# A change to a kernel

A Trainium2 kernel in raw Bass. Each change is traced through the code before it is run; then its result is given, and at the end why.

## The inputs

The reference program's inputs, by name, type and shape:

~~~text
x: float32 [1250, 768]
src: int32 [41250]
dst: int32 [41250]
L0_gnn_W: float32 [768, 768]
L0_gnn_b: float32 [768]
L1_gnn_W1: float32 [768, 1024]
L1_gnn_a_src1: float32 [4, 256]
L1_gnn_a_dst1: float32 [4, 256]
L1_gnn_b1: float32 [1024]
L1_gnn_g1: float32 [1024]
L1_gnn_be1: float32 [1024]
L1_gnn_Wr1: float32 [768, 1024]
L1_gnn_br1: float32 [1024]
L1_gnn_W2: float32 [1024, 768]
L1_gnn_a_src2: float32 [1, 768]
L1_gnn_a_dst2: float32 [1, 768]
L1_gnn_b2: float32 [768]
L1_gnn_g2: float32 [768]
L1_gnn_be2: float32 [768]
L1_gnn_Wr2: float32 [1024, 768]
L1_gnn_br2: float32 [768]
~~~

## The kernel

This version passes the check below. Parts that the changes do not touch are left out, as marked.

~~~python
from contextlib import ExitStack
import concourse.bass as bass
from concourse import mybir
P = 128
N = 1250
T = -(-N // P)
NP = T * P
LAST = N - (T - 1) * P
E = 41250
ET = -(-E // P)
D = 768
KD = D // P
H, HID = 4, 256
HC = H * HID
KH = HC // P
HS = HID + 2
XS = D + 2
WSCALE = 64.0
LN_EPS = 1e-5
SOFTMAX_EPS = 1e-16
SLOPE = 0.2
NEG_BIG = -3e38
WD = 16
NB = NP // WD
SUBS = P // WD
G = 6
GP = G // 2
KSLOTS, CSLOTS = 4, 3
ETP = -(-ET // G) * G
IOTAS = 8
TAIL = 1
PACK = 10
W_LAG = 2
HELD = 5
FETCH_LAG = 4
HS_FIRST = 3
def pieces_until(b):
    return max(0, min(b + 1 - W_LAG, KD)) if b < SUBS else KD + (b + 1 - SUBS) * ((T - 1) * KD - HELD) // (NB - SUBS)
def done_block(t):
    return next(b for b in range(NB) if pieces_until(b) >= (t + 1) * KD)
FETCH = {done_block(t) + 2: t + 2 for t in range(T - 2)}
G_SHIFT = 18
G_INVERSE = -(-2 ** G_SHIFT // G)
EG = -(-ET // P)
KS = 2 * NP
PAD_DST = 2000
RANGE_BIG = 1024.0
F16_EXACT = 2048
C1 = 5
W1C = C1 * P
PSLOTS = 5
ESLOTS = 6
LEAD = 2
EVICT_AT, SUMS_AT, SCALE_AT = 4, 5, 8
NORM_AT = {9: 0, 18: 1}
TR_AT = {11: 0, 20: 1}
H1_AT = {15: 0, 26: 1}
W2_AT = (17, 21, 23, 27, 30, 33, 36, 38)
DOT_AT = {12: 4, 20: 5, 28: 6, 36: 7}
EARLY_DOTS = KH - len(DOT_AT)
EARLY = len(NORM_AT)
LAYER2 = ["tr2", "x0", "tr3", "x1", "x2", "tr4", "x3", "tr5", "x4", "tr6", "r0", "x5", "tr7", "r1", "tr8", "x6", "tr9", "x7", "x8", "x9"]
AHEAD_R = 2
WR1_AT = {5: (0,), 6: (1, 2), 7: (3,), 8: (4, 5)}
C2 = 2
W2C = C1 * P
HALVES = T // C1
E2SLOTS, F2SLOTS = 4, 2
AHEAD = 2
PAIRS = 3
R2_AFTER = {1: 5, 4: 6, 7: 7, 10: 8, 13: 9}
ATT_BANKS = [[(ch * C1 + j) % 8 for j in range(C1)] for ch in range(H)]
ATT_BANKS += [[(4 + ch * C1 + j) % 6 for j in range(C1)] for ch in range(H)]
def bank_reader(ch, j):
    users = [c * C1 + i for c in range(ch) for i in range(C1) if ATT_BANKS[c][i] == ATT_BANKS[ch][j]]
    return banks_read(users[-1] // C1, users[-1] % C1 + 1) if users else 0
def banks_read(ch, n):
    return ch * 2 * C1 + n
def bank_runs(ch):
    starts = [j for j in range(C1) if j == 0 or ATT_BANKS[ch][j] != ATT_BANKS[ch][j - 1] + 1] + [C1]
    return list(zip(starts, starts[1:]))
KB = 1024
def gnn_program(nc, x, src, dst, W0, b0, W1, a_src1, a_dst1, b1, g1, be1, Wr1, br1,
                W2, a_src2, a_dst2, b2, g2, be2, Wr2, br2, out):
    dt = mybir.dt
    f32, f16, bf16, i32, i16, u16 = dt.float32, dt.float16, dt.bfloat16, dt.int32, dt.int16, dt.uint16
    ALU, AX, ACT = mybir.AluOpType, mybir.AxisListType, mybir.ActivationFunctionType
    ds = bass.ds
    bytes_of = {f32: 4, i32: 4, f16: 2, bf16: 2, i16: 2, u16: 2}
    with ExitStack() as ctx:
        def sem(name):
            return ctx.enter_context(nc.semaphore(name))
        ARENA = 207 * KB
        arena = ctx.enter_context(nc.sbuf_tensor("arena", [P, ARENA // 4], f32))
        psum = ctx.enter_context(nc.psum_tensor("psum", [P, 8 * 512], f32))
        def at(byte, shape, dtype, parts=P):
            n = 1
            for s in shape:
                n *= s
            size = n * bytes_of[dtype]
            assert byte % 4 == 0 and byte + size <= ARENA, (byte, shape)
            v = arena[0:parts, byte // 4:byte // 4 + -(-size // 4)]
            if dtype != f32:
                v = v.bitcast(dtype)
            v = v[:, 0:n]
            if len(shape) == 2:
                v = v.rearrange("p (a b) -> p a b", a=shape[0])
# ... lines 108 to 111 left out
        def small(shape, dtype, parts=P):
            nonlocal pos
            v = at(pos, shape, dtype, parts)
            n = 1
            for s in shape:
                n *= s
            pos += -(-n * bytes_of[dtype] // 4) * 4
            return v
        ident = small([P], f32)
        SELF = (T - 1) * WD
# ... lines 122 to 150 left out
        w2a_lo = small([KH, 2], f16)
        ssum = small([C1], f32)
        rsum = small([C1], f32)
        n_groups = small([NB], i32, 1)
        thr = small([2], f32, NB)
# ... lines 156 to 158 left out
        assert pos <= 4 * KB, pos
        par_rows = at(4 * KB, [4, HC], f32)
        CT = at(20 * KB, [T, NP], u16)
        assert T * NP * 2 == 25 * KB
# ... lines 163 to 170 left out
        packed = at(late_pos + 4 * ETP, [NB], i32, 1)
        assert 4 * ETP + 4 * NB <= 16 * 10 * T + 8 * C1
        RING = G * (T * WD + P) * 2
        ring_key = [at(4 * KB + i * RING, [GP, T * WD, 2], f16) for i in range(KSLOTS)]
        ring_lo = [at(4 * KB + i * RING + G * T * WD * 2, [GP, P, 2], f16) for i in range(KSLOTS)]
        lo_io = at(125 * KB + 512, [P, 2], i16)
        KEY_IO = 4 * T * WD
        key_io = [at((17 * KB + 512 if j < SUBS // 2 else 92 * KB + 512 - SUBS // 2 * KEY_IO) + j * KEY_IO, [T * WD, 2], i16)
                  for j in range(SUBS)]
        assert KSLOTS * RING <= 13 * KB + 512 and SUBS // 2 * KEY_IO <= 2 * KB + 512
# ... lines 181 to 196 left out
        range_t, range_at, groups, g_tiles, g_latest, odd, first_up = [
            at(30 * KB + KB * i, [2 * NB if i == 0 else NB], i32, 1) for i in range(7)]
        wst0 = [at((70 + 3 * i) * KB, [D], f32) for i in range(KD)]
        c_hi = at(45 * KB, [T, NP], f16)
# ... lines 201 to 223 left out
        ee = [at(79 * KB + 2560 * i, [W1C], f32) for i in range(ESLOTS)]
        att = [at((b + 4 * j) * KB, [HC], f32) for b in (95, 126) for j in range(C1)]
        r_ld = [at(115 * KB, [HC], f32), at(119 * KB, [HC], f32)]
        h1t_hi = [at((b + 2 * j) * KB, [KH, P], f16) for b in (146, 95) for j in range(C1)]
        h1t_lo = [at((b + 2 * j) * KB, [KH, P], f16) for b in (156, 105) for j in range(C1)]
        uv_row = [[at(b * KB + 2560 * i, [W1C], f32) for i in range(2)] for b in (180, 166)]
# ... lines 230 to 262 left out
        y2 = [at(95 * KB + 3 * KB * i, [D], f32) for i in range(2)]
        y3 = [at(101 * KB + 3 * KB * i, [D], f32) for i in range(2)]
        r2_ld = [at(107 * KB, [D], f32), at(110 * KB, [D], f32)]
        def bank(i, n=512, parts=P):
            return psum[0:parts, 512 * i:512 * i + n]
# ... lines 268 to 279 left out
        p_att2 = [psum[:, 2048 * i:2048 * i + 2048].rearrange("p (j n) -> p j n", j=C2) for i in range(2)]
        x1_d = nc.dram_tensor("x1_scratch", [T, P, D], f32).ap()
        r1_d = nc.dram_tensor("r1_scratch", [T, P, HC], f32).ap()
        r2_d = nc.dram_tensor("r2_scratch", [T, P, D], f32).ap()
        neg_d = nc.dram_tensor("neg_scratch", [P, T * NP], bf16).ap()
        as_d = nc.dram_tensor("as_scratch", [8 * NP], f32).ap()
        uv_d = nc.dram_tensor("uv_scratch", [8 * NP], f32).ap()
        def everywhere(row):
            return row.rearrange("(a n) -> a n", a=1).to_broadcast([P, row.shape[0]])
        S = {n: sem(n) for n in """
# ... lines 290 to 308 left out
            def steps_done(new=0):
                nonlocal here
                here += new
                return here + before
            def enter_loop(i, steps):
                nonlocal before
                outside = (here, before)
                before = before + i * steps
                return outside
            def leave_loop(outside, rounds, steps):
                nonlocal here, before
                assert here - outside[0] == steps, (here - outside[0], steps)
                here, before = outside[0] + rounds * steps, outside[1]
# ... lines 322 to 326 left out
        W_ROWS = [(W0, KD), (W1, KD), (Wr1, KD), (W2, KH), (Wr2, KH)]
        W_FIRST = [sum(k for _, k in W_ROWS[:i]) for i in range(5)]
        W_STAGE = [wst0, wst1, wstr1, wst2, wstr2]
        W_PARTS = [[[hi[:, k, :] for k in range(kn)], [lo[:, k, :] for k in range(kn)]]
                   for hi, lo, kn in ((w0_hi, w0_lo, KD), (w1_hi, w1_lo, KD), (wr1_hi, wr1_lo, KD))] + [
                       [[w2[k][:, m, 0:D] for k in range(KH)] for m in range(2)], [wr2_hi, wr2_lo]]
        PRODUCTS = [(step[0], int(step[-1])) for step in LAYER2 if step[0] != "t"] + [("r", t) for t in range(AHEAD_R, T)]
# ... lines 334 to 338 left out
        def _(sp):
# ... lines 340 to 346 left out
            def weights(i, ks=None):
                for k in ks if ks is not None else range(W_ROWS[i][1]):
                    q = W_FIRST[i] + k
                    slots = len(W_STAGE[i])
                    before = q - (slots if k >= slots else 6)
                    if before >= 0:
                        sp.wait_ge(S["w_hi"], before + 1)
                        sp.wait_ge(S["w_lo"], before + 1)
                    sp.dma_start(W_STAGE[i][k % slots], W_ROWS[i][0][k * P:(k + 1) * P, :]).then_inc(S[f"w_in{q % 6}"], 16)
# ... lines 356 to 373 left out
            def dot_row(k):
                if k >= EARLY_DOTS:
                    sp.wait_ge(S["w2a_ok"], k - 1)
                sp.dma_start(W2_DOTS[k][0], W2[k * P:(k + 1) * P, :]).then_inc(S[f"w2a_in{k % 2}"], 16)
# ... lines 378 to 385 left out
            def rows(c, h):
                sp.wait_ge(S["uv_free"], c * H + h + 1)
                for part in range(2):
                    sp.dma_start(uv_row[h % 2][part],
                                 everywhere(uv_d[(part * H + h) * NP + c * W1C:(part * H + h) * NP + (c + 1) * W1C])).then_inc(S[f"uvr{h % 2}"], 16)
            for t in range(T):
                if t == T - 2:
# ... lines 393 to 408 left out
            def residual(t):
                if t >= 2:
                    sp.wait_ge(S["h1_ok"], t - 1)
                sp.dma_start(r_ld[t % 2], r1_d[t]).then_inc(S[f"r_in{t % 2}"], 16)
# ... lines 413 to 425 left out
            for name, row, slot in (("par_br2", br2, 3), ("par_be2", be2, 2)):
                sp.dma_start(par_rows[:, slot, 0:D], everywhere(row)).then_inc(S[name], 16)
            sp.dma_start(r_early, x1_d[0]).then_inc(S["xb_in0"], 16)
            rows(1, 1)
# ... lines 430 to 446 left out
            def r2_store(t):
                sp.wait_ge(S["r2_sb"], t + 1)
                sp.dma_start(r2_d[t], r_early if t < AHEAD_R else r2_st[t % 2]).then_inc(S[f"r2_out{t % 2}"], 16)
            r2_store(0)
            sp.wait_ge(S["r2_out0"], 16)
# ... lines 452 to 480 left out
        def _(pool):
# ... lines 482 to 505 left out
            def param(name, row, slot, n=HC):
                pool.dma_start(par_rows[:, slot, 0:n], everywhere(row)).then_inc(S[name], 16)
            flat = "h c -> (h c)"
            pool.wait_ge(S["blk_done"], NB)
# ... lines 510 to 522 left out
            pool.wait_ge(S["br1_ok"], 2)
            pool.tensor_scalar(par_rows[0:2, 3, :], par_rows[0:2, 3, :], WSCALE, None, ALU.mult).then_inc(S["br1_ok"], 1)
            pool.wait_ge(S["br1_ok"], 3)
            pool.wait_ge(S["x1_ok"], T)
# ... lines 527 to 532 left out
            pool.wait_ge(S["x1_out"], 16 * T)
            pool.tensor_copy(br1_parts, par_rows[0:2, 3, :]).then_inc(S["br1_ok"], 1)
            pool.wait_ge(S["br1_ok"], 4)
            for i in range(2):
                cols = slice(i * HC // 2, (i + 1) * HC // 2)
                pool.tensor_scalar(br1_less, br1_parts[:, cols], not_first[0:2], None, ALU.mult).then_inc(S["br1_ok"], 1)
                pool.wait_ge(S["br1_ok"], 5 + 2 * i)
                pool.tensor_tensor(br1_parts[:, cols], br1_less, par_rows[0:2, 3, cols], ALU.add).then_inc(S["br1_ok"], 1)
                pool.wait_ge(S["br1_ok"], 6 + 2 * i)
            param("par_a2s", a_src2.rearrange(flat), 3, D)
# ... lines 543 to 559 left out
            pool.sem_inc(S["ln2_rstd"], 1)
            def root(n, js):
                pool.wait_ge(S["ln2_var"], n + 1)
                pool.wait_ge(S["ln2_rstd"], n + 1)
                pool.tensor_tensor(rstd2[:, js], veps2[:, js], half[:, js], ALU.pow).then_inc(S["ln2_rstd"], 1)
            with pool.Fori(0, PAIRS) as c:
                root(c * 2, slice(0, C2))
# ... lines 567 to 571 left out
        def _(pe):
# ... lines 573 to 583 left out
            def transposes(t):
                pe.wait_ge(S[f"x_in{t}"], 16)
                if t >= 2:
                    pe.wait_ge(S["h_read"], t - 1)
                else:
                    pe.wait_ge(S["ident_ok"], 4)
                for k in range(KD):
                    last = pe.transpose(p_out[t % 2][:, k * P:(k + 1) * P], x_sb[:, t, k * P:(k + 1) * P], ident)
                last.then_inc(S["x_tr"], 1)
            def less_high(t):
                pe.wait_ge(S["xt_hi_ok"], t + 1)
                for a, b in ((0, 4), (4, KD)):
                    for k in range(a, b):
                        pe.matmul(p_out[t % 2][:, k * P:(k + 1) * P], x_sb[:, t, k * P:(k + 1) * P], ident,
                                  start=(k == a), stop=False, is_transpose=True)
                    last = pe.matmul(p_out[t % 2][:, a * P:b * P], less_h, xt_hi[:, a:b, t * P:(t + 1) * P], start=False, stop=True)
                last.then_inc(S["x_tr"], 1)
# ... lines 601 to 609 left out
            def product(o, lhs, rhs, t, kn, width, ks=None, begun=False):
                for k in ks or range(kn):
                    for n, part in enumerate(lhs):
                        for m, w in enumerate(rhs[:2 - n]):
                            for a in range(0, width, 512):
                                b = min(a + 512, width)
                                ins = pe.matmul(o[:, a:b], part[:, k, ds(t * P, P)], w[:, k, a:b],
                                                start=(not begun and k == 0 and n == 0 and m == 0), stop=(k == kn - 1 and n == 1))
                return ins
            NODE_PARTS = {"hh": (xt_hi, w0_hi), "lh": (xt_lo, w0_hi), "hl": (xt_hi, w0_lo)}
            BEGUN = {0: ("hh", "lh"), 1: ("hh",)}
            def node_parts(t, k, names, counted=False):
                for name in names:
                    part, w = NODE_PARTS[name]
                    for a, b in ((0, 512), (512, D)):
                        last = pe.matmul(p_out[t % 2][:, a:b], part[:, k, t * P:(t + 1) * P], w[:, k, a:b],
                                         start=(k == 0 and name == "hh"), stop=(k == KD - 1 and name == "hl"))
                        if counted:
                            last.then_inc(S["blk_done"], 1)
                            counted = False
                return last
# ... lines 631 to 635 left out
            def project_nodes(t, k, counted=False):
                if t == 0:
                    pe.wait_ge(S["w_lo"], k + 1)
                if k == 0:
                    pe.wait_ge(S["xt_lo_ok"], t + 1)
                last = node_parts(t, k, [name for name in NODE_PARTS if name not in BEGUN.get(t, ())], counted)
                if k == KD - 1:
                    last.then_inc(S["h_done"], 1)
# ... lines 644 to 663 left out
            def degrees(t):
                for n, made in ((0, "blk_free"), (1, "clo_ok")):
                    pe.wait_ge(S[made], t + 1 if n else (t + 1) * SUBS)
                    for k in range(T):
                        c = c_lo[:, t, k, :] if n else c_hi[:, k, t * P:(t + 1) * P]
                        last = pe.matmul(p_deg[:, n * T + t:n * T + t + 1], c, ones_h[:, 0:1], start=(k == 0), stop=(k == T - 1))
                last.then_inc(S["deg_done"], 1)
# ... lines 671 to 699 left out
            with pe.Fori(0, T // 2) as i:
                for par in range(2):
                    t = i * 2 + par
                    pe.wait_ge(S["gcn_read"], t + 1)
                    def aggregate(counts, k, low=False):
                        for n, part in enumerate((hs_hi, hs_lo)):
                            for a, b in ((0, 512), (512, D)):
                                ins = pe.matmul(p_out[par][:, a:b], counts, part[:, k, a:b],
                                                start=(not low and k == 0 and n == 0),
                                                stop=(not low and k == T - 1 and n == 1))
                        return ins
# ... lines 711 to 721 left out
            def slot_read(t, last):
                if last and last[0] == "neg":
                    pe.wait_ge(S["neg_ok"], last[1] + 1)
                elif last:
                    pe.wait_ge(S["x1t_lo_ok"], last[1] + 3)
            used = [None, None]
            for what, t, *k in X1_ORDER:
# ... lines 729 to 735 left out
                elif what == "neg":
# ... lines 737 to 740 left out
                    used[t % 2] = (what, t)
                elif what == "part":
                    if k[0] == 0:
                        if t == 0:
# ... lines 745 to 757 left out
            for t in range(T):
                o = p_x[t % 2]
                if t < 2:
                    pe.wait_ge(S["xl_read"], T + 1 + t)
                else:
                    pe.wait_ge(S["r1_read"], t - 1)
                for a in (0, 512):
# ... lines 765 to 775 left out
            def product2(o, t, rhs, ks=range(KH), width=D):
                for k in ks:
                    for n, part in enumerate((h1t_hi[t], h1t_lo[t])):
                        for m, w in enumerate(rhs[:2 - n]):
                            for a, b in ((0, 512), (512, width)):
                                ins = pe.matmul(o[:, a:b], part[:, k, :], w[k][:, a:b],
                                                start=(k == 0 and n == 0 and m == 0), stop=(k == KH - 1 and n == 1))
                return ins
            def xl2_tile(t):
                pe.wait_ge(S["h1t_lo_ok"], t + 1)
                product2(p_x[X2_SLOT[t]], t, W2_WIDE, range(KH), XS).then_inc(S["xl2_done"], 1)
            def h1_transposes(t):
                pe.wait_ge(S["h1_ok"], t + 1)
                if t:
                    pe.wait_ge(S["h1t_lo_ok"], t)
                for k in range(KH):
                    last = pe.transpose(p_h[:, k * P:(k + 1) * P], att[t][:, k * P:(k + 1) * P], ident)
                last.then_inc(S["h1_tr"], 1)
            def attend1(n):
                ch, k = n // T, n % T
                pe.wait_ge(S["pf_ok"], n + 1)
                for j in range(C1):
                    if k == 0 and bank_reader(ch, j):
                        pe.wait_ge(S["att_read"], bank_reader(ch, j))
                    elif ch == 0 and k == 0 and j in (2, 4):
                        pe.wait_ge(S["r1_read"], T - 2 + j // 2)
                    last = pe.matmul(p_att[:, ATT_BANKS[ch][j], 0:HID + 1], pf[n % PSLOTS][:, j * P:(j + 1) * P],
                                     xl[ch % H][:, k, 0:HID + 1], start=(k == 0), stop=(k == T - 1))
                last.then_inc(S["p_free"], 1)
# ... lines 805 to 810 left out
            def rows_of(column, tiles, o):
                for i, t in enumerate(tiles):
                    last = pe.matmul(o[:, i * P:(i + 1) * P], column[:, t:t + 1].to_broadcast([P, P]), ident, start=True, stop=True)
                return last
            def r2_first(t):
                product2(p_x[R2_SLOT[t]], t, W_PARTS[4], range(KH // 2))
            def r2_second(t):
                product2(p_x[R2_SLOT[t]], t, W_PARTS[4], range(KH // 2, KH)).then_inc(S["r2_done"], 1)
            def slot_free(i):
                if i < 2:
                    pe.wait_ge(S["att_read"], banks_read(2 * H - 1, C1 - 2 * (1 - i)))
                else:
                    what, t = PRODUCTS[i - 2]
                    pe.wait_ge(S["xl2_lo_ok" if what == "x" else "r2_sb"], t + 1)
            pe.wait_ge(S["w_lo"], W_FIRST[4])
            pe.wait_ge(S["w2x_ok"], 4)
            for step in LAYER2:
                t = int(step[-1])
                if step[:-1] == "tr":
                    h1_transposes(t)
                else:
                    slot_free(PRODUCTS.index((step[0], t)))
                    if step[0] == "x":
                        xl2_tile(t)
                    else:
                        pe.wait_ge(S["w_lo"], W_FIRST[4] + KH)
                        r2_first(t)
                        r2_second(t)
            for t in range(AHEAD_R, T):
                slot_free(PRODUCTS.index(("r", t)))
                r2_first(t)
                if t == AHEAD_R:
                    pe.wait_ge(S["as2_ok"], 1)
                    rows_of(asd[:, 0, :], range(8), p_as2[0])
                    rows_of(asd[:, 0, :], range(8, T), p_as2[1]).then_inc(S["as2_rows"], 1)
                elif t in UV2_AT:
                    half = UV2_AT.index(t)
                    pe.wait_ge(S["uv2_ok"], 1)
                    if half:
                        pe.wait_ge(S["uvr2"], 2)
                    for part in range(2):
                        last = rows_of(uv[:, part, :], range(half * C1, (half + 1) * C1), p_row2[part])
                    last.then_inc(S["uv2_rows"], 1)
                r2_second(t)
            pe.wait_ge(S["xl2_ones"], 1)
            pe.wait_ge(S["uvr2"], 2 * HALVES)
            for t in range(T):
                c, j = t // C2, t % C2
                if t in (1, 2):
                    pe.wait_ge(S["r2_sb"], T - 2 + t)
                if c >= 2:
                    pe.wait_ge(S["att2_read"], c - 1)
                for part in (((512, D), (0, 512)) if t == T - 1 else (None,)):
                    for k in range(T):
                        n = t // C1 * T + k
                        if t % C1 == 0:
                            pe.wait_ge(S["pl2_ok"], n + 1)
                        for m, (p, xl2, ones) in enumerate(((pp_hi, xl2_hi, 1), (pp_hi, xl2_lo, 0), (pp_lo, xl2_hi, 1))):
                            for a, b in ((part,) if part else ((0, 512), (512, D))):
                                b += ones if b == D else 0
                                last = pe.matmul(p_att2[c % 2][:, j, a:b], p[n][:, t % C1 * P:(t % C1 + 1) * P], xl2[:, k, a:b],
                                                 start=(k == 0 and m == 0), stop=(k == T - 1 and m == 2))
                    last.then_inc(S["att2_done"], 1)
        @block.scalar
        def _(act):
            def cast(out_, in_, signal, scale=1.0):
                act.activation(out_, in_, ACT.Copy, scale=scale).then_inc(signal, 1)
            def weights(i, ks=None):
                for k in ks if ks is not None else range(W_ROWS[i][1]):
                    q = W_FIRST[i] + k
                    act.wait_ge(S[f"w_in{q % 6}"], 16 * (q // 6 + 1))
                    cast(W_PARTS[i][0][k], W_STAGE[i][k % len(W_STAGE[i])], S["w_hi"], WSCALE)
            def xt_high(t):
                act.wait_ge(S["x_tr"], t + 1 if t < 2 else t + 3)
                cast(xt_hi[:, :, t * P:(t + 1) * P], p_out[t % 2].rearrange("p (k n) -> p k n", k=KD), S["xt_hi_ok"])
            def xt_rest(t):
                act.wait_ge(S["x_tr"], t + 3)
                cast(xt_lo[:, :, t * P:(t + 1) * P], p_out[t % 2].rearrange("p (k n) -> p k n", k=KD), S["xt_lo_ok"])
            def node_evict(t):
                act.wait_ge(S["h_done"], t + 1)
                cast(h_sb[:, t, :], p_out[t % 2], S["h_read"], 1 / WSCALE)
            xt_high(0)
            xt_high(1)
            weights(0, [0])
            xt_rest(0)
            weights(0, [1])
            xt_rest(1)
            weights(0, range(2, KD))
            for b in range(NB):
                t, j = b // SUBS, b % SUBS
                act.wait_ge(S["blk_done"], b + 1)
                for m, signal in ((CT, "ct_ok"), (c_hi, "blk_free")):
                    cast(m[:, :, b * WD:(b + 1) * WD], p_c[b % CSLOTS].rearrange("p (k j) -> p k j", k=T), S[signal])
                if b in FETCH:
                    xt_high(FETCH[b])
                for n in range(T - 1):
                    if done_block(n) == b:
# ... lines 908 to 923 left out
            def r1_evict(t):
                act.wait_ge(S["r1_done"], t + 1)
                if t >= 2:
                    act.wait_ge(S[f"r1_out{t % 2}"], 16 * (t // 2))
                cast(r_st[t % 2], p_x[t % 2], S["r1_read"], 1 / WSCALE)
# ... lines 929 to 931 left out
            def xl2_high(t):
                act.wait_ge(S["xl2_done"], t + 1)
                cast(xl2_hi[:, t, 0:D], p_x[X2_SLOT[t]][:, 0:D], S["xl2_hi_ok"], 1 / WSCALE)
            def h1_high(t):
                act.wait_ge(S["h1_tr"], t + 1)
                cast(h1t_hi[t], p_h.rearrange("p (k n) -> p k n", k=KH), S["h1t_hi_ok"])
            def evict(ch):
                act.wait_ge(S["p_free"], (ch + 1) * T)
                for a, b in bank_runs(ch):
                    first = ATT_BANKS[ch][a]
                    act.activation(ssum[:, a:b], p_att[:, first:first + b - a, HID:HID + 1].rearrange("p j n -> p (j n)"), ACT.Copy)
                for j in range(C1):
                    cast(att[ch // H * C1 + j][:, ch % H * HID:(ch % H + 1) * HID], p_att[:, ATT_BANKS[ch][j], 0:HID], S["att_read"])
            def scale(ch):
                act.wait_ge(S["rsum_ok"], ch + 1)
                act.wait_ge(S["att_read"], banks_read(ch, C1))
                for j in range(C1):
                    part = att[ch // H * C1 + j][:, ch % H * HID:(ch % H + 1) * HID]
                    act.activation(part, part, ACT.Copy, scale=rsum[:, j:j + 1]).then_inc(S["att_read"], 1)
            def exps(n):
                ch, k, s = n // T, n % T, n % ESLOTS
                if k == EVICT_AT and ch:
                    evict(ch - 1)
                if k == SCALE_AT and ch:
                    scale(ch - 1)
                act.wait_ge(S["larger_ok"], n + 1)
                act.activation(ee[s], ee[s], ACT.Exp, bias=as_s[:, ch % H, k:k + 1]).then_inc(S["ex_ok"], 1)
# ... lines 959 to 963 left out
            for n in range(H * T):
                if n in W2_AT:
# ... lines 966 to 968 left out
                    if k == KH - 1:
                        act.wait_ge(S["w2a_split"], 2)
                        for m, part in enumerate((w2a_hi, w2a_lo)):
                            cast(w2_rows[:, :, m, D:XS], part[:, 0:KH - 1, :], S["w2x_ok"])
                            cast(w2_last[:, m, D:XS], part[:, KH - 1, :], S["w2x_ok"])
                if n in H1_AT:
                    h1_high(H1_AT[n])
# ... lines 976 to 1002 left out
            def shift_rows(half):
                act.wait_ge(S["uv2_rows"], half + 1)
                for part, row in enumerate((u2_row, v2_row)):
                    cast(row[:, half * W2C:(half + 1) * W2C], p_row2[part], S["uvr2"])
            def exps2(n):
                half, k = n // T, n % T
                if k == 0:
                    act.wait_ge(S["uvr2"], 2 * (half + 1))
                if n >= E2SLOTS:
                    act.wait_ge(S["pl2_ok"], n - E2SLOTS + 1)
                if n >= F2SLOTS:
                    act.wait_ge(S["g2_ok"], n - F2SLOTS + 1)
                for e, row, a in ((ee1[n % E2SLOTS], u2_row, asd), (ee2[n % F2SLOTS], v2_row, as_s)):
                    act.activation(e, row[:, half * W2C:(half + 1) * W2C], ACT.Exp, bias=a[:, 0, k:k + 1]).then_inc(S["ex2_ok"], 1)
            def high2(n):
                if n == T:
                    act.wait_ge(S["r2_done"], C1)
                elif n == T + 8:
                    act.wait_ge(S["r2_done"], T)
                act.wait_ge(S["pf2_ok"], n + 1)
                cast(pp_hi[n], ee1[n % E2SLOTS], S["ph2_ok"])
# ... lines 1024 to 1034 left out
        def _(dve):
            steps_done, enter_loop, leave_loop = step_count()
            def weights(i, ks=None):
                for k in ks if ks is not None else range(W_ROWS[i][1]):
                    q = W_FIRST[i] + k
                    dve.wait_ge(S[f"w_in{q % 6}"], 16 * (q // 6 + 1))
                    dve.wait_ge(S["w_hi"], q + 1)
                    dve.scalar_tensor_tensor(W_PARTS[i][1][k], W_STAGE[i][k % len(W_STAGE[i])], WSCALE, W_PARTS[i][0][k],
                                             ALU.mult, ALU.subtract).then_inc(S["w_lo"], 1)
# ... lines 1044 to 1051 left out
            dve.tensor_copy(lo_f, lo_i).then_inc(S["keys_prep"], 1)
            dve.tensor_reduce(tmm[:, 0, :], dst_f, axis=AX.X, op=ALU.min).then_inc(S["keys_prep"], 1)
            dve.tensor_reduce(tmm[:, 1, :], dst_f, axis=AX.X, op=ALU.max).then_inc(S["keys_prep"], 1)
            dve.wait_ge(S["iotas"], 1)
# ... lines 1056 to 1075 left out
            dve.wait_ge(S["dve"], steps_done(1))
            dve.tensor_reduce(span[:, 0:1], r_c, axis=AX.X, op=ALU.min).then_inc(S["dve"], 1)
            dve.wait_ge(S["dve"], steps_done(1))
            dve.tensor_reduce(span[:, 1:2], r_d, axis=AX.X, op=ALU.max).then_inc(S["dve"], 1)
# ... lines 1080 to 1085 left out
            dve.wait_ge(S["dve"], steps_done(1))
            dve.tensor_tensor(span[:, 0:1], span[:, 0:1], endm1, ALU.min).then_inc(S["ranges_f"], 1)
            dve.wait_ge(S["ranges_t"], 1)
            dve.tensor_copy(range_t, p_rng).then_inc(S["dve"], 1)
# ... lines 1090 to 1101 left out
            steps_done(1)
            dve.tensor_tensor(first_t, first_t, g_latest, ALU.min).then_inc(S["dve"], 1)
            dve.wait_ge(S["dve"], steps_done(1))
            dve.tensor_scalar(odd, first_t, 1, None, ALU.bitwise_and).then_inc(S["dve"], 1)
# ... lines 1106 to 1111 left out
            def xt_low(t):
                dve.wait_ge(S["xt_hi_ok"], t + 1)
                cols = slice(t * P, (t + 1) * P)
                dve.tensor_tensor(xt_lo[:, :, cols], p_out[t % 2].rearrange("p (k n) -> p k n", k=KD), xt_hi[:, :, cols],
                                  ALU.subtract).then_inc(S["xt_lo_ok"], 1)
# ... lines 1117 to 1127 left out
                    def pairs(v, width):
                        return v[:, ds(g, G)].rearrange("p (a c) -> p a c", c=2).unsqueeze(2).to_broadcast([P, GP, width, 2])
# ... lines 1130 to 1134 left out
            def low_counts(t):
                dve.wait_ge(S["blk_free"], (t + 1) * SUBS)
                cols = slice(t * P, (t + 1) * P)
                dve.tensor_tensor(c_lo[:, t], CT[:, :, cols], c_hi[:, :, cols], ALU.subtract).then_inc(S["clo_ok"], 1)
# ... lines 1139 to 1169 left out
            def moments(y, width, signal):
                for m in range(2):
                    ins = dve.bn_stats(stats[:, m, :], y[:, m * width // 2:(m + 1) * width // 2])
                ins.then_inc(S["dve"], 1)
                dve.wait_ge(S["dve"], steps_done(1))
                dve.bn_aggr(mv, stats.rearrange("p a b -> p (a b)")).then_inc(S["dve"], 1)
                dve.wait_ge(S["dve"], steps_done(1))
                dve.tensor_scalar(veps, mv[:, 1:2], LN_EPS, None, ALU.add).then_inc(signal, 1)
            def x1t_low(t):
                dve.wait_ge(S["x1t_hi_ok"], t + 1)
                dve.tensor_tensor(x1t_lo[:, :, t * P:(t + 1) * P], p_tr[t % 2].rearrange("p (k n) -> p k n", k=KD),
                                  x1t_hi[:, :, t * P:(t + 1) * P], ALU.subtract).then_inc(S["x1t_lo_ok"], 1)
            dve.wait_ge(S["par_b0"], 16)
            for t in range(T):
# ... lines 1184 to 1186 left out
                dve.wait_ge(S["gcn_read"], t + 3)
                dve.tensor_tensor(y, y, par_rows[:, 2, 0:D], ALU.add).then_inc(S["dve"], 1)
                if t == T - 1:
                    x1t_low(0)
# ... lines 1191 to 1197 left out
            def mask(t):
                dve.wait_ge(S["neg_tr"], t + 1)
                dve.tensor_scalar(neg[:, t, :], p_neg[t % 2], 0.0, NEG_BIG, ALU.is_equal, ALU.mult).then_inc(S["neg_ok"], 1)
            def max_as(row, col, t, out_, mask):
                dve.wait_ge(S["dve"], steps_done() - 1)
                dve.tensor_tensor_reduce(out=out_, in0=mask, in1=row, scale=1.0, scalar=NEG_BIG,
                                         op0=ALU.add, op1=ALU.max, accum_out=mx[:, col, t:t + 1]).then_inc(S["dve"], 1)
                steps_done(1)
            def project(t, heads, width, psum_, junk_, rows=(0, 1)):
                if t:
                    dve.wait_ge(S["dve"], steps_done())
                for j in range(2 * heads):
                    a = slice(j % heads * width, (j % heads + 1) * width)
                    ins = dve.tensor_tensor_reduce(out=junk_[:, j, :], in0=psum_[:, a], in1=par_rows[:, rows[j // heads], a], scale=1.0,
                                                   scalar=0.0, op0=ALU.mult, op1=ALU.add, accum_out=asd_w[:, j, t:t + 1])
                ins.then_inc(S["dve"], 1)
                steps_done(1)
            dve.wait_ge(S["par_a1s"], 16)
            dve.wait_ge(S["par_a1d"], 16)
            def xl_evict(t):
                for i, pair in enumerate(xl_pairs):
                    cols = slice(2 * i * HID, 2 * (i + 1) * HID)
                    ins = dve.scalar_tensor_tensor(pair[:, :, t, 0:HID], p_x[t % 2][:, cols].rearrange("p (h n) -> p h n", h=2), 1 / WSCALE,
                                                   par_rows[:, 2, cols].rearrange("p (h n) -> p h n", h=2), ALU.mult, ALU.add)
                ins.then_inc(S["xl_read"], 1)
# ... lines 1223 to 1245 left out
            def w2_dot(k):
                dve.wait_ge(S[f"w2a_in{k % 2}"], 16 * (k // 2 + 1))
                if k:
                    dve.wait_ge(S["w2a_ok"], k)
                for j, row in enumerate((3, 2)):
                    ins = dve.tensor_tensor_reduce(out=W2_DOTS[k][1], in0=W2_DOTS[k][0], in1=par_rows[:, row, 0:D], scale=1.0, scalar=0.0,
                                                   op0=ALU.mult, op1=ALU.add, accum_out=asd_w[:, j, k:k + 1])
                    if j == 0:
                        ins.then_inc(S["dve"], 1)
                        dve.wait_ge(S["dve"], steps_done(1))
                ins.then_inc(S["w2a_ok"], 1)
# ... lines 1257 to 1265 left out
            def shifts(heads, signal):
                ad, z, m = asd[:, heads:2 * heads, :], zz[:, 0:heads, :], mm[:, 0:heads, :]
                dve.tensor_tensor(z, mx[:, 0:heads, :], ad, ALU.add).then_inc(S["dve"], 1)
                dve.wait_ge(S["dve"], steps_done(1))
                dve.scalar_tensor_tensor(m, z, SLOPE, z, ALU.mult, ALU.max).then_inc(S["dve"], 1)
                dve.wait_ge(S["dve"], steps_done(1))
                dve.tensor_tensor(uv[:, 0:heads, :], ad, m, ALU.subtract).then_inc(S["dve"], 1)
                dve.wait_ge(S["dve"], steps_done(1))
                dve.scalar_tensor_tensor(uv[:, heads:2 * heads, :], ad, SLOPE, m, ALU.mult, ALU.subtract).then_inc(signal, 1)
# ... lines 1275 to 1283 left out
            def w2_dots_split():
                dots = asd_w[:, 0:2, 0:KH].rearrange("p j k -> p k j")
                dve.wait_ge(S["w2a_ok"], KH)
                dve.tensor_scalar(w2a_hi, dots, WSCALE, None, ALU.mult).then_inc(S["w2a_split"], 1)
                dve.wait_ge(S["w2a_split"], 1)
                dve.scalar_tensor_tensor(w2a_lo, dots, WSCALE, w2a_hi, ALU.mult, ALU.subtract).then_inc(S["w2a_split"], 1)
            def xl2_low(t):
                p = p_x[X2_SLOT[t]]
                dve.wait_ge(S["xl2_hi_ok"], t + 1)
                dve.tensor_scalar(asd[:, 0:2, t:t + 1].rearrange("p j a -> p (j a)"), p[:, D:XS], 1 / WSCALE, None, ALU.mult).then_inc(S["dve"], 1)
                steps_done(1)
                dve.scalar_tensor_tensor(xl2_lo[:, t, 0:D], p[:, 0:D], 1 / WSCALE, xl2_hi[:, t, 0:D],
                                         ALU.mult, ALU.subtract).then_inc(S["xl2_lo_ok"], 1)
            def sums(ch):
                dve.wait_ge(S["att_read"], banks_read(ch, C1))
                dve.tensor_scalar(ssum, ssum, SOFTMAX_EPS, None, ALU.add).then_inc(S["dve"], 1)
                dve.wait_ge(S["dve"], steps_done(1))
                dve.reciprocal(rsum, ssum).then_inc(S["rsum_ok"], 1)
            def larger(n):
                ch, k, s = n // T, n % T, n % ESLOTS
                if k == 0:
                    dve.wait_ge(S[f"uvr{ch % 2}"], (ch // 2 + 1) * 32)
                if n >= ESLOTS:
                    dve.wait_ge(S["pf_ok"], n - ESLOTS + 1)
                u_row, v_row = uv_row[ch % 2]
                dve.scalar_tensor_tensor(ee[s], u_row, asd[:, ch % H, k:k + 1], v_row, ALU.add, ALU.max).then_inc(S["larger_ok"], 1)
                if k == T - 1:
                    dve.wait_ge(S["larger_ok"], n + 1)
                    dve.sem_inc(S["uv_free"], 1)
            def make_weights(n):
                ch, k, s = n // T, n % T, n % ESLOTS
                if n + LEAD < 2 * H * T:
                    larger(n + LEAD)
                if k == SUMS_AT and ch:
                    sums(ch - 1)
                if n >= PSLOTS:
                    dve.wait_ge(S["p_free"], n - PSLOTS + 1)
                dve.wait_ge(S["ex_ok"], n + 1)
                dve.scalar_tensor_tensor(pf[n % PSLOTS], ee[s], 1.0, CT[:, k, ds(ch // H * W1C, W1C)],
                                         ALU.min, ALU.mult).then_inc(S["pf_ok"], 1)
            def norm_start(t):
                y = att[t]
                dve.wait_ge(S["att_read"], banks_read(t // C1 * H + H - 1, C1 + t % C1 + 1))
                moments(y, HC, S["ln_var"])
                dve.scalar_tensor_tensor(y, y, mv[:, 0:1], par_rows[:, 1, :], ALU.subtract, ALU.mult).then_inc(S["dve"], 1)
                steps_done(1)
            def norm_end(t):
                y = att[t]
                dve.wait_ge(S["ln_rstd"], t + 2)
                dve.wait_ge(S["dve"], steps_done())
                dve.scalar_tensor_tensor(y, y, rstd, par_rows[:, 0, :], ALU.mult, ALU.add).then_inc(S["dve"], 1)
                dve.wait_ge(S["dve"], steps_done(1))
                dve.wait_ge(S[f"r_in{t % 2}"], (t // 2 + 1) * 16)
                dve.scalar_tensor_tensor(y, y, 0.0, r_ld[t % 2], ALU.max, ALU.add).then_inc(S["h1_ok"], 1)
            def h1_low(t):
                dve.wait_ge(S["h1t_hi_ok"], t + 1)
                dve.tensor_tensor(h1t_lo[t], p_h.rearrange("p (k n) -> p k n", k=KH), h1t_hi[t], ALU.subtract).then_inc(S["h1t_lo_ok"], 1)
# ... lines 1341 to 1360 left out
            def xb_sum(t):
                xb = r_early if t < AHEAD_R else xb_ld[t % 2]
                dve.wait_ge(S[f"xb_in{t % 2}"], 16 * (t // 2 + 1))
                dve.tensor_tensor(xb, xb, par_rows[:, 3, 0:D], ALU.add).then_inc(S["dve"], 1)
                dve.wait_ge(S["dve"], steps_done(1))
            def r2_evict(t):
                dve.wait_ge(S["r2_done"], t + 1)
                if t >= 2:
                    dve.wait_ge(S[f"r2_out{t % 2}"], 16 * (t // 2))
                to, xb = (r_early, r_early) if t < AHEAD_R else (r2_st[t % 2], xb_ld[t % 2])
                dve.scalar_tensor_tensor(to, p_x[R2_SLOT[t]][:, 0:D], 1 / WSCALE, xb, ALU.mult, ALU.add).then_inc(S["r2_sb"], 1)
            norm_start(2)
            norm_end(2)
# ... lines 1374 to 1395 left out
            dve.wait_ge(S["par_be2"], 16)
            dve.tensor_tensor(par_rows[:, 3, 0:D], par_rows[:, 3, 0:D], par_rows[:, 2, 0:D], ALU.add).then_inc(S["dve"], 1)
            steps_done(1)
            norm_start(7)
# ... lines 1400 to 1423 left out
            dve.wait_ge(S["dve"], steps_done(1))
            dve.wait_ge(S["asr2"], 16 + 2)
            def max2(first, end):
                for i in range(first, end):
                    dve.wait_ge(S[f"x_in{i}"], 32)
                    max_as(as2_row, 0, i, junk2[i % 2], neg2[i])
            max2(0, 4)
            r2_evict(2)
            xb_sum(3)
            max2(4, 8)
            r2_evict(3)
            xb_sum(4)
            max2(8, T)
            dve.wait_ge(S["dve"], steps_done())
            shifts(1, S["uv2_ok"])
            r2_evict(4)
            xb_sum(5)
            def low2(n):
                dve.wait_ge(S["ph2_ok"], n + 1)
                dve.tensor_tensor(pp_lo[n], ee1[n % E2SLOTS], pp_hi[n], ALU.subtract).then_inc(S["pl2_ok"], 1)
            for n in range(HALVES * T):
                half, k, e = n // T, n % T, ee1[n % E2SLOTS]
                dve.wait_ge(S["ex2_ok"], n * 2 + 2)
                dve.tensor_tensor(e, e, ee2[n % F2SLOTS], ALU.max).then_inc(S["g2_ok"], 1)
                if n >= 2:
                    low2(n - 2)
                dve.wait_ge(S["g2_ok"], n + 1)
                dve.scalar_tensor_tensor(e, e, 1.0, CT[:, k, half * W2C:(half + 1) * W2C], ALU.min, ALU.mult).then_inc(S["pf2_ok"], 1)
                if n in R2_AFTER:
                    r2_evict(R2_AFTER[n])
                    if R2_AFTER[n] + 1 < T:
                        xb_sum(R2_AFTER[n] + 1)
            low2(HALVES * T - 2)
            low2(HALVES * T - 1)
            dve.wait_ge(S["par_b2"], 16)
            dve.wait_ge(S["par_g2"], 16)
            LAST_CUTS = (0, 512, D)
            def spread(j, part, ends):
                for m in part:
                    ins = dve.bn_stats(stats2[:, j, m * 6:(m + 1) * 6], y2[j][:, ends[m]:ends[m + 1]])
                return ins
            def moments2(js, pieces):
                for j in js:
                    ins = dve.bn_aggr(mv2[:, j, :], stats2[:, j, 0:6 * pieces])
                ins.then_inc(S["dve"], 1)
                dve.wait_ge(S["dve"], steps_done(1))
                dve.tensor_scalar(veps2[:, js[0]:js[-1] + 1], mv2[:, js[0]:js[-1] + 1, 1:2].rearrange("p j a -> p (j a)"), LN_EPS, None,
                                  ALU.add).then_inc(S["ln2_var"], 1)
            HALF_CUTS = (0, D // 2, D)
            def finish(first, end, n, read):
                js = [t % C2 for t in range(first, end)]
                c, a, b = first // C2, js[0], js[-1] + 1
                acc = p_att2[c % 2]
                dve.wait_ge(S["att2_done"], end)
                dve.tensor_scalar(ssum[:, a:b], acc[:, a:b, D:D + 1].rearrange("p j n -> p (j n)"), SOFTMAX_EPS, None, ALU.add).then_inc(S["dve"], 1)
                dve.wait_ge(S["dve"], steps_done(1))
                dve.reciprocal(rsum[:, a:b], ssum[:, a:b]).then_inc(S["dve"], 1)
                dve.wait_ge(S["dve"], steps_done(1))
                if end < T:
                    for j in js:
                        ins = dve.scalar_tensor_tensor(y2[j], acc[:, j, 0:D], rsum[:, j:j + 1], par_rows[:, 0, 0:D], ALU.mult, ALU.add)
                    ins.then_inc(S["att2_read"], 1)
                    dve.wait_ge(S["att2_read"], read)
                    for j in js:
                        ins = spread(j, (0, 1), HALF_CUTS)
                else:
                    j, left, right = js[0], slice(0, 512), slice(512, D)
                    dve.scalar_tensor_tensor(y2[j][:, right], acc[:, j, right], rsum[:, j:j + 1], par_rows[:, 0, right],
                                             ALU.mult, ALU.add).then_inc(S["att2_read"], 1)
                    dve.wait_ge(S["att2_read"], read)
                    spread(j, (1,), LAST_CUTS)
                    dve.wait_ge(S["att2_done"], end + 1)
                    dve.scalar_tensor_tensor(y2[j][:, left], acc[:, j, left], rsum[:, j:j + 1], par_rows[:, 0, left],
                                             ALU.mult, ALU.add).then_inc(S["att2_read"], 1)
                    dve.wait_ge(S["att2_read"], read + 1)
                    ins = spread(j, (0,), LAST_CUTS)
                ins.then_inc(S["dve"], 1)
                dve.wait_ge(S["dve"], steps_done(1))
                moments2(js, 2)
                for j in js:
                    ins = dve.scalar_tensor_tensor(y2[j], y2[j], mv2[:, j, 0:1], par_rows[:, 1, 0:D], ALU.subtract, ALU.mult)
                ins.then_inc(S["dve"], 1)
                dve.wait_ge(S["ln2_rstd"], n + 2)
                dve.wait_ge(S["dve"], steps_done(1))
                for j in js:
                    dve.wait_ge(S[f"r2_in{j}"], (c + 1) * 16)
                    dve.scalar_tensor_tensor(y2[j], y2[j], rstd2[:, j:j + 1], r2_ld[j], ALU.mult, ALU.add).then_inc(S["r2_used"], 1)
                dve.wait_ge(S["r2_used"], end)
                for j in js:
                    ins = spread(j, (0, 1), HALF_CUTS)
                ins.then_inc(S["dve"], 1)
                dve.wait_ge(S["dve"], steps_done(1))
                moments2(js, 2)
                dve.wait_ge(S["ln2_rstd"], n + 3)
                dve.wait_ge(S["out_dma"], (c * C2 + 1) * 16)
                for j in js:
                    for m in range(2 if end == T else 1):
                        cols = slice(m * D // 2, (m + 1) * D // 2) if end == T else slice(0, D)
                        dve.tensor_scalar(y3[j][:, cols], y2[j][:, cols], mv2[:, j, 0:1], rstd2[:, j:j + 1],
                                          ALU.subtract, ALU.mult).then_inc(S["out_ok"], 1)
            for c in range(PAIRS):
                finish(c * C2, (c + 1) * C2, c * 2, c + 1)
            for i in range(T - PAIRS * C2):
                t = PAIRS * C2 + i
                finish(t, t + 1, 2 * PAIRS + 2 * i, PAIRS + 1 + i)
_INS = ["x", "src", "dst", "L0_gnn_W", "L0_gnn_b", "L1_gnn_W1", "L1_gnn_a_src1", "L1_gnn_a_dst1", "L1_gnn_b1",
        "L1_gnn_g1", "L1_gnn_be1", "L1_gnn_Wr1", "L1_gnn_br1", "L1_gnn_W2", "L1_gnn_a_src2", "L1_gnn_a_dst2",
        "L1_gnn_b2", "L1_gnn_g2", "L1_gnn_be2", "L1_gnn_Wr2", "L1_gnn_br2"]
def kernel(**inputs):
# ... lines 1533 to 1538 left out
    for name in _INS:
        a = _np.ascontiguousarray(inputs[name])
        arrays[f"in_{name}_dram"] = a
        args.append(nc.dram_tensor(f"in_{name}_dram", a.shape, _mybir.dt.from_np(a.dtype), kind="ExternalInput").ap())
    out = nc.dram_tensor("out_dram", (N, D), _mybir.dt.float32, kind="ExternalOutput").ap()
# ... lines 1544 to 1547 left out
~~~

## The check

Each version is built for the chip and then run in the instruction-level simulator with its race detector on. The run must end, and the outputs must be finite and agree with the reference within bounds. A version can fail by a data race, a semaphore race, a deadlock, NaN or inf, wrong values, a read of memory that it has not written, or a refusal by the build. The simulator fills memory that was never written with NaN and refuses most reads of bytes that still belong to an earlier tile.

## Change 1, to the kernel above

~~~diff
--- before.py
+++ after.py
@@ -68,6 +68,7 @@
 E2SLOTS, F2SLOTS = 4, 2
 AHEAD = 2
 PAIRS = 3
+LAST_CUT = 256
 R2_AFTER = {1: 5, 4: 6, 7: 7, 10: 8, 13: 9}
 ATT_BANKS = [[(ch * C1 + j) % 8 for j in range(C1)] for ch in range(H)]
 ATT_BANKS += [[(4 + ch * C1 + j) % 6 for j in range(C1)] for ch in range(H)]
@@ -860,13 +861,13 @@
                     pe.wait_ge(S["r2_sb"], T - 2 + t)
                 if c >= 2:
                     pe.wait_ge(S["att2_read"], c - 1)
-                for part in (((512, D), (0, 512)) if t == T - 1 else (None,)):
+                for part in ((((LAST_CUT, 512), (512, D)), ((0, LAST_CUT),)) if t == T - 1 else (((0, 512), (512, D)),)):
                     for k in range(T):
                         n = t // C1 * T + k
                         if t % C1 == 0:
                             pe.wait_ge(S["pl2_ok"], n + 1)
                         for m, (p, xl2, ones) in enumerate(((pp_hi, xl2_hi, 1), (pp_hi, xl2_lo, 0), (pp_lo, xl2_hi, 1))):
-                            for a, b in ((part,) if part else ((0, 512), (512, D))):
+                            for a, b in part:
                                 b += ones if b == D else 0
                                 last = pe.matmul(p_att2[c % 2][:, j, a:b], p[n][:, t % C1 * P:(t % C1 + 1) * P], xl2[:, k, a:b],
                                                  start=(k == 0 and m == 0), stop=(k == T - 1 and m == 2))
@@ -1457,7 +1458,7 @@
             low2(HALVES * T - 1)
             dve.wait_ge(S["par_b2"], 16)
             dve.wait_ge(S["par_g2"], 16)
-            LAST_CUTS = (0, 512, D)
+            LAST_CUTS = (0, LAST_CUT, D)
             def spread(j, part, ends):
                 for m in part:
                     ins = dve.bn_stats(stats2[:, j, m * 6:(m + 1) * 6], y2[j][:, ends[m]:ends[m + 1]])
@@ -1487,7 +1488,7 @@
                     for j in js:
                         ins = spread(j, (0, 1), HALF_CUTS)
                 else:
-                    j, left, right = js[0], slice(0, 512), slice(512, D)
+                    j, left, right = js[0], slice(0, LAST_CUT), slice(LAST_CUT, D)
                     dve.scalar_tensor_tensor(y2[j][:, right], acc[:, j, right], rsum[:, j:j + 1], par_rows[:, 0, right],
                                              ALU.mult, ALU.add).then_inc(S["att2_read"], 1)
                     dve.wait_ge(S["att2_read"], read)
~~~

### Trace

1. The hunks, in order.
- Hunk 1 adds `LAST_CUT = 256`.
- Hunk 2 (TensorE, last loop): for `t == T - 1` the two parts become columns (256,512)+(512,768), then (0,256). It touches `p_att2[c % 2][:, j, a:b]` and the placing of `att2_done`.
- Hunk 3 iterates `for a, b in part`.
- Hunk 4 sets `LAST_CUTS = (0, 256, 768)`, the `bn_stats` widths over `y2[j]`.
- Hunk 5 (VectorE, `finish`): `left` = 0:256 and `right` = 256:768, on `acc`, `y2[j]` and `par_rows`.

2. Constants. T = ceil(1250/128) = 10, D = 768, C2 = 2, C1 = 5. For t = 9: c = 4, j = 1, n = 10 + k. `p_att2[0]` is `psum[:, 0:2048]` split in two, so j = 1 starts at fp32 column 1024. Columns 0:512 of that slot are bank 2, and columns 512:1024 are bank 3.

3. Tiles t = 0, 4, 8. The outer tuple holds one part, `((0, 512), (512, D))`. This is the same matmul sequence as before, with one `att2_done` increment per tile. After t = 8 the count is 9. Nothing changes for these tiles.

4. Tile 9, matmul legality. The outputs are (256,512), (512,769 or 768) and (0,256), each inside one bank and at most 257 columns wide. `b += ones if b == D` still fires only on the (512, D) piece, so the sum column 768 is written in part one. The operands are slices of the same SBUF views, at element-aligned offsets.

5. Are the accumulation bits intact? In part one at k = 0, m = 0, `start` is set on bank 2 (256:512) and on bank 3, once per bank. The rest accumulate through k = 9, m = 2. Part two sets `start` on bank 2 at columns 0:256. The Trainium skill, page "PSUM — Partial Sum Buffer", states that such a matmul clears the written-bits of the whole bank but not the data, and that matmuls start and complete in program order. The group on 256:512 has finished by then and takes no further accumulation, so its values survive.

6. Semaphore counts. `last.then_inc(S["att2_done"], 1)` runs once per part: 10 after part one and 11 after part two. The last call is `finish(9, 10, 12, 7)`, from i = 3: n = 6 + 6 = 12, read = 3 + 1 + 3 = 7. It waits `att2_done >= end` = 10 and later `>= end + 1` = 11, and both are reached. `att2_read` is 6 after three pairs and tiles 6, 7, 8; `right` makes 7 and `left` makes 8, which match `read` and `read + 1`. No wait is unsatisfiable and no increment was added.

7. Is bank 2 read while TensorE writes it?
- At `att2_done` = 10, VectorE reads `acc[:, 1:2, D:D + 1]` (bank 3), runs `reciprocal`, then issues `scalar_tensor_tensor(y2[j][:, right], acc[:, j, right], ...)`.
- With `right` = 256:768 this reads PSUM columns 1280:1792, which is bank 2 (1280:1536) and bank 3 (1536:1792), on all 128 partitions.
- TensorE goes straight into part two. The only wait in the inner loop is `pl2_ok` under `t % C1 == 0`, and 9 % 5 = 4, so it does not fire. The `att2_read` wait, for c - 1 = 3, stands before both parts.
- Part two issues 10 × 3 = 30 matmuls into columns 1024:1280, bank 2, on all 128 partitions.
- VectorE waits for 11 only after the `right` read. No semaphore orders that read against those 30 writes.
- The same PSUM page states that a TensorE write and a VectorE read on one bank and quadrant collide even on disjoint columns, raising an error and returning wrong data, and that guarding must go by bank.
- Before the change, `right` was 512:768, wholly in bank 3, while part two wrote only bank 2. The cut at 512 was the bank boundary; 256 is not.
- Finding: an unordered read and write on bank 2.

8. `bn_stats` widths. `spread(j, (1,), LAST_CUTS)` now covers 512 columns (256:768) and `(0,)` covers 256. The earlier cuts gave 256 and 512, so the widths are swapped and the largest stays 512. Both six-column groups of `stats2` are written before `moments2(js, 2)` aggregates them.

9. `y2[1]` coverage. `right` and `left` together span 0:768. Each `spread` follows its `att2_read` wait (7, then 8), so no unwritten byte is read. The `left` read of bank 2 follows `att2_done >= 11` and is ordered.

10. The definitions of `xl2_hi`, `xl2_lo`, `pp_hi` and `stats2` are left out; the finding does not depend on them.

11. Weighing. The build should accept every operand, the counts close, and the values in each column are complete when read. The one fault is step 7: the read of `acc[:, j, right]` shares bank 2 with part two, and the missing order holds on every schedule. The bytes are disjoint, so a detector that compares only addresses would let it pass, but a bank conflict counts as a race in this check. The forecast is a data race on PSUM bank 2 at the last tile.

Verdict before the run: it fails with a data race (chance of passing: 20 in 100).

### Result

The version failed with a data race.

~~~text
PsumBankConflict: PSUM bank conflict (core 0): DVE READ(psum) and the earlier PE WRITE(psum) both use PSUM bank 2, partitions 0-31, and nothing orders them: the earlier instruction is PE instruction #4613 and engine DVE is only synchronized with PE instructions through #4583.
Prior Instruction I-6586 :  PE Matmult out=[dt.float32@psum_set+1024:[[4096, 128], [1, 256]]] in=[dt.float16@arena_set+40754:[[105984, 128], [1, 256]], dt.float16@arena_set+44032:[[105984, 128], [1, 128]]] start_tensor_calc=False stop_tensor_calc=True tile_size=(128, 128) tile_position=(0, 0)  update:S[att2_done]++1
Current Instruction I-11664 : DVE TensorScalarPtr wait:S[dve]>=256 out=[dt.float32@arena_set+25344:[[52992, 128], [1, 512]]] in=[dt.float32@psum_set+1280:[[4096, 128], [1, 512]], dt.float32@arena_set+807:[[52992, 128], [1, 1]], dt.float32@arena_set+1280:[[52992, 128], [1, 512]]] op0=AluOpType.mult reverse0=False op1=AluOpType.add reverse1=False apply_transpose=False is_tensor_scalar_addr=False is_scalar_tensor_tensor=True is_tensor_tensor_scan=False negate_second_output=False  update:S[att2_read]++1
~~~

## Trying a fix

Step 7 found this: I-11664 is the `right` read, 512 columns from 1280; I-6586, PE #4613, closes part two at 1024 in bank 2. The known order ends at #4583, thirty matmuls earlier, part one's end. Part two needs a bank that no pending read uses.

~~~diff
--- before.py
+++ after.py
@@ -863,4 +863,8 @@
                     pe.wait_ge(S["att2_read"], c - 1)
                 for part in ((((LAST_CUT, 512), (512, D)), ((0, LAST_CUT),)) if t == T - 1 else (((0, 512), (512, D)),)):
+                    side, col = c % 2, j
+                    if part == ((0, LAST_CUT),):
+                        pe.wait_ge(S["att2_read"], PAIRS + 1)
+                        side, col = 1 - c % 2, 0
                     for k in range(T):
                         n = t // C1 * T + k
@@ -870,5 +874,5 @@
                             for a, b in part:
                                 b += ones if b == D else 0
-                                last = pe.matmul(p_att2[c % 2][:, j, a:b], p[n][:, t % C1 * P:(t % C1 + 1) * P], xl2[:, k, a:b],
+                                last = pe.matmul(p_att2[side][:, col, a:b], p[n][:, t % C1 * P:(t % C1 + 1) * P], xl2[:, k, a:b],
                                                  start=(k == 0 and m == 0), stop=(k == T - 1 and m == 2))
                     last.then_inc(S["att2_done"], 1)
@@ -1495,5 +1499,5 @@
                     spread(j, (1,), LAST_CUTS)
                     dve.wait_ge(S["att2_done"], end + 1)
-                    dve.scalar_tensor_tensor(y2[j][:, left], acc[:, j, left], rsum[:, j:j + 1], par_rows[:, 0, left],
+                    dve.scalar_tensor_tensor(y2[j][:, left], p_att2[1 - c % 2][:, 0, left], rsum[:, j:j + 1], par_rows[:, 0, left],
                                              ALU.mult, ALU.add).then_inc(S["att2_read"], 1)
                     dve.wait_ge(S["att2_read"], read + 1)
~~~

Part two now writes bank 4, last used by tile 6, whose read brings `att2_read` to 4, the count now awaited. The `right` read keeps banks 2 and 3; the `left` read of bank 4 follows `att2_done` 11. Tile 6's `finish` needs only `att2_done` 7, so the new wait cannot deadlock. No increment changes. What remains is a fault in left-out lines or the swapped `bn_stats` widths, both unlikely. Chance of passing: 92 in 100.

The patched version passed the check.

The pass confirms that part two in bank 4, with its wait for `att2_read` 4, closes the conflict, and that the swapped `bn_stats` widths give values within bounds. It cures the fault and keeps the cut at 256; part two now also depends on tile 6's read. "Tile 6's `finish` needs only `att2_done` 7" is too wide: `finish` also waits for `ln2_rstd`, `r2_in` and `out_dma`. For tile 6 these waits come after the `att2_read` increment that part two awaits. The same waits in the three pairs before it come first in VectorE's order, and part of what raises those semaphores is in left-out lines. The run shows that the new wait is met. The patched version was not run on a chip.

## Why change 1 failed

The rule is in the Trainium skill, page "PSUM — Partial Sum Buffer": two engines on one bank and quadrant need ordering, even on disjoint columns. In the original kernel the same lines were protected by the cut at 512, the bank boundary. By that page, an overlap on a chip raises a collision error and mostly gives the reader wrong data (not run).

The trace in hindsight. Step 7 decided it, with the true cause. The failing result settles the doubt of step 11: the detector checks by bank, not only by address. It also confirms that the build accepts the operands of steps 4 and 8. The run of the patched version reached the counts of step 6 and they closed. It did not test step 5's claim about a second `start` in bank 2, because part two now starts in bank 4. Step 1 miscounts: the diff has four hunks, and its hunks 2 and 3 are one; nothing rests on that. Step 4 relied on the left-out shapes of `xl2_hi`, `xl2_lo` and `pp_hi`; step 10 noted that their definitions are not printed.

To carry over. When a change moves the column at which a PSUM accumulator is split so that one part is read while TensorE still writes the other, convert both parts to bank numbers (512 fp32 columns each). They must share no bank and quadrant unless a semaphore orders the read against those matmuls.
